# A change to a kernel

A Trainium2 kernel in Tile for eight cores. Each change is traced through the code before it is run; then its result is given, and at the end why.

## The inputs

From the reference program:

~~~python
kernel_name = 'mk_adj_resnorm_d1_adj_r2_d9d0b1'
_drawn_inputs = setup_float32
def setup_float32(seed: int=0):
    np.random.seed(seed)
    _w = jnp.asarray
    def _rec_inputs():
        import jax
        import jax.numpy as jnp
        _gk = jax.random.key(0)
        x = -0.0005207 + 1.001 * jax.random.normal(jax.random.fold_in(_gk, 1), (8192, 128), jnp.float32)
        _a = jax.random.bernoulli(jax.random.fold_in(_gk, 2), 0.000488281, (8192, 8192))
        _a = jnp.logical_or(_a, jnp.swapaxes(_a, -1, -2))
        _a = jnp.logical_or(_a, jnp.eye(8192, dtype=bool))
        _af = _a.astype(jnp.float32)
        adj = _af
        return (x, adj)
    x, adj = _rec_inputs()
    def _L0_gnn_setup():
        import jax, jax.numpy as jnp
        import numpy as np
        NEG_INF = -9000000000000000.0
        NEG_SLOPE = 0.2
        key = jax.random.key(0)
        k1, k2, k3, k4 = jax.random.split(key, 4)
        N, d_in, d_out = (4096, 128, 128)
        x = jax.random.normal(k1, (N, d_in), dtype=jnp.float32)
        adj = jax.random.randint(k2, (N, N), 0, 2).astype(jnp.float32)
        W = jax.random.normal(k3, (d_in, d_out), dtype=jnp.float32) * (1.0 / np.sqrt(d_in))
        a = jax.random.normal(k4, (2 * d_out,), dtype=jnp.float32) * (1.0 / np.sqrt(2 * d_out))
        return {'x': x, 'adj': adj, 'W': W, 'a': a}
    _L0_gnn_all = _L0_gnn_setup()
    _L0_gnn_in = {k: v for k, v in _L0_gnn_all.items() if k in ('W', 'a')}
    del _L0_gnn_all
    return {'x': x, 'adj': adj, 'L0_gnn_W': _L0_gnn_in['W'], 'L0_gnn_a': _L0_gnn_in['a']}
def setup_float32(seed=0):
    import zlib
    import numpy as np
    out = dict(_drawn_inputs(seed))
    spreads = {}
    factors = {}
    for name, (base, spread) in spreads.items():
        noise = np.random.default_rng([zlib.crc32(name.encode()), seed]).standard_normal(out[name].shape)
        drawn = base * np.exp(spread * noise) if base else spread * noise
        out[name] = jnp.asarray(drawn.astype(out[name].dtype))
    for name, factor in factors.items():
        out[name] = (out[name] * factor).astype(out[name].dtype)
    return out
def setup_inputs():
    return {k: jnp.asarray(v).astype(jnp.bfloat16) for k, v in setup_float32(0).items()}
~~~

## The kernel

This version passes the check below.

~~~python
from concourse import bass, mybir
from concourse.libnrt import PhysicalAddress, get_dma_mask_from_physical, logical_to_physical_core_id
BF = mybir.dt.bfloat16
F32 = mybir.dt.float32
Alu = mybir.AluOpType
Act = mybir.ActivationFunctionType
AX = mybir.AxisListType
ENG = mybir.EngineType
D = 128
R = 1024
RT = R // 128
U = 32
NP = 4
PC = 2
NO = RT // PC
LIM = 40.0
LOGK = -40.0
RCLAMP = 2.718281828 ** (0.8 * LIM + 0.5 + LOGK)
def input_shard_spec():
    return {"adj": (("core_a", "core_b", "hbm"), None), "x": (("core_a", "core_b", "hbm"), None)}
def kernel(tc, ins, outs):
    nc = tc.nc
    x, adj, W, a = ins["x"], ins["adj"], ins["L0_gnn_W"], ins["L0_gnn_a"]
    out = outs[0]
    SYNC = mybir.DependencyInfo(mybir.DependencyClass.Sync, mybir.DependencyReason.DATA)
    LAG = 4
    order = [(0, c) for c in range(LAG)]
    for c in range(LAG, 16):
        order += [(0, c), (1, c - LAG)]
    order += [(1, c) for c in range(16 - LAG, 16)]
    POOL_UNITS = {1, 3, 5, 7, 10, 12, 14, 17, 19, 21, 23}
    NBUF = 15
    with (
        tc.sbuf_pool(name="const", bufs=1) as cp,
        tc.sbuf_pool(name="adjp", bufs=NBUF) as ap_,
        tc.sbuf_pool(name="work", bufs=3) as wp,
        tc.psum_pool(name="psum", bufs=1) as pp,
        tc.manual_schedule(),
    ):
        def const(name, shape, dtype=F32):
            return cp.tile(shape, dtype, name=name)
        x_own = const("x_own", [128, RT, D], BF)
        w_sb = const("w_sb", [128, D], BF)
        a_sb = const("a_sb", [128, 2, D], BF)
        ident = const("ident", [128, 128], BF)
        ident_f = const("ident_f", [128, 128])
        zero = const("zero", [128, 512], BF)
        mhalf = const("mhalf", [128, PC])
        logk = const("logk", [128, 1])
        prod = const("prod", [128, 2, D])
        wa = const("wa", [128, 2])
        wa4 = const("wa4", [128, 4], BF)
        wlo = const("wlo", [128, 2])
        wsb = const("wsb", [128, 2, 128], BF)
        wmean = const("wmean", [128, 1])
        wc = const("wc", [128, D], BF)
        xT = [const(f"xT{al}", [128, 2, 64, 4], BF) for al in range(2)]
        xTn = [xT[n // 4][:].rearrange("d h q t -> d (h q t)")[:, n % 4 * 128:n % 4 * 128 + 128] for n in range(RT)]
        xTo = [xT[al][:].rearrange("d h q t -> d t (h q)") for al in range(2)]
        xw_own = [const(f"xw_own{k}", [128, 2, D], BF) for k in range(NP)]
        xw = const("xw", [128, NP, 8, 2, D], BF)
        t_own = const("t_own", [128, RT])
        c_own = const("c_own", [128, RT])
        tcol = const("tcol", [128, 8, RT])
        s_own = const("s_own", [128, RT])
        ts0 = const("ts0", [128, RT, 4])
        rb = const("rb", [128, 2, 2, 256], BF)
        b_col = const("b_col", [128, 8, RT])
        adjd = const("adjd", [128, RT], BF)
        ro = const("ro", [128, RT])
        bo = const("bo", [128, RT])
        nod = const("nod", [128, RT])
        dfix = const("dfix", [128, RT])
        dg = const("dg", [128, RT, 128], BF)
        rec = const("rec", [128, D + 1])
        every = const("every", [128, 8, RT, D], BF)
        y_all = const("y_all", [128, RT, D], BF)
        xc = const("xc", [128, RT, D])
        xs = const("xs", [128, RT])
        xm = const("xm", [128, RT])
        zs = const("zs", [128, RT, 2, 64])
        v = const("v", [128, RT, D])
        vj = const("vj", [128, PC, D], BF)
        ss = const("ss", [128, RT])
        rstd = const("rstd", [128, RT])
        rs = const("rs", [128, RT])
        nc.sync.dma_start(out=x_own[:].rearrange("p (a t) d -> p a t d", a=2), in_=x[:, :].rearrange("(a p t) d -> p a t d", a=2, t=4))
        nc.scalar.dma_start(out=w_sb[:], in_=W[:, :])
        nc.sync.dma_start(out=a_sb[:], in_=a[:].rearrange("(o k d) -> o k d", o=1, k=2).to_broadcast([128, 2, D]))
        adj_v = adj[:, :].rearrange("(a p t) (r k j) -> p a t k r j", a=2, t=4, r=8, k=NP)
        adj_t = []
        def load_adj(after=None):
            u = len(adj_t)
            at = ap_.tile([128, 4, 2, 256], BF, name="at")
            al, c = order[u]
            k, r = c // 4, c % 4 * 2
            ld = nc.sync.dma_start(out=at[:], in_=adj_v[:, al, :, k, r:r + 2, :])
            if after is not None:
                tc.add_manual_dep(ld.ins, after.ins.name, SYNC, reason="behind the exchange")
            adj_t.append(at)
        for _ in range(2):
            load_adj()
        pid = nc.sync.partition_id()
        nc.gpsimd.memset(ident[:], 1.0)
        nc.gpsimd.affine_select(out=ident[:], in_=ident[:], pattern=[[-1, 128]], compare_op=Alu.is_equal,
                                fill=0.0, base=0, channel_multiplier=1)
        nc.vector.memset(zero[:], 0.0)
        nc.vector.memset(logk[:], LOGK)
        nc.vector.memset(mhalf[:], -0.5)
        nc.vector.tensor_copy(ident_f[:], ident[:])
        zT = pp.tile([128, 2, 512], F32, name="zT")
        sc = zT[:, 0, 0:RT * 4].rearrange("p (n k) -> p n k", k=4)
        for _ in range(6):
            nc.tensor.matmul(zT[:, 1, :], zero[:, 0:128], zero[:], start=True, stop=True)
        nc.vector.tensor_tensor(prod[:], a_sb[:], w_sb[:].rearrange("p (o d) -> p o d", o=1).to_broadcast([128, 2, D]),
                                Alu.mult)
        nc.vector.tensor_reduce(out=wa[:], in_=prod[:], axis=AX.X, op=Alu.add)
        pt = pp.tile([128, 2, 8, 128], BF, name="pta", bufs=3)
        for h in range(2):
            for k in range(4):
                nc.tensor.transpose(pt[:, h, k, :], x_own[:, h * 4 + k, :], ident[:])
        nc.vector.tensor_copy(xTo[0], pt[:, 0, 0:4])
        nc.scalar.copy(xTo[1], pt[:, 1, 0:4])
        nc.vector.tensor_copy(wa4[:, 0:2], wa[:])
        nc.vector.tensor_tensor(wlo[:], wa[:], wa4[:, 0:2], Alu.subtract)
        nc.vector.tensor_copy(wa4[:, 2:4], wlo[:])
        for n in range(RT):
            nc.tensor.matmul(sc[:, n, :], xTn[n], wa4[:], start=True, stop=True)
        for k in range(2):
            nc.vector.tensor_scalar(wsb[:, k, :], zero[:, 0:128], wa4[:, 2 * k:2 * k + 1], None, Alu.add)
        nc.vector.tensor_reduce(out=wmean[:], in_=w_sb[:], axis=AX.X, op=Alu.add)
        nc.vector.tensor_copy(ts0[:], sc)
        t_inst = nc.vector.tensor_tensor(t_own[:], ts0[:, :, 1], ts0[:, :, 3], Alu.add)
        nc.vector.tensor_scalar(wmean[:], wmean[:], -1.0 / D, None, Alu.mult)
        nc.vector.tensor_scalar(wc[:], w_sb[:], wmean[:], None, Alu.add)
        nc.scalar.activation(c_own[:], t_own[:], Act.Exp, scale=0.2)
        pw = pp.tile([128, 2, 4, D], F32, name="pta", bufs=3)
        sbc = pp.tile([128, 2, 512], F32, name="pta", bufs=3)
        def mm_xw(n):
            nc.tensor.matmul(pw[:, n // 4, n % 4, :], xTn[n], wc[:], start=True, stop=True)
        mm_xw(0)
        mm_xw(1)
        for al in range(2):
            for h in range(2):
                for k in range(2):
                    nc.tensor.matmul(sbc[:, al, h * 256:(h + 1) * 256], wsb[:, k, :],
                                     xT[al][:, h].rearrange("d q t -> d t q"),
                                     start=k == 0, stop=k == 1)
        for n in range(2, RT):
            mm_xw(n)
        def evac_xw(k, engine):
            c = c_own[:, 2 * k:2 * k + 2]
            if engine is nc.vector:
                nc.vector.tensor_copy(xw_own[k][:, :, D - 1], c)
            else:
                nc.scalar.copy(xw_own[k][:, :, D - 1], c)
            for e in range(2):
                n = 2 * k + e
                src, dst = pw[:, n // 4, n % 4, 0:D - 1], xw_own[k][:, e, 0:D - 1]
                if engine is nc.vector:
                    last = nc.vector.tensor_scalar(dst, src, c[:, e:e + 1], None, Alu.mult)
                else:
                    last = nc.scalar.activation(dst, src, Act.Copy, scale=c[:, e:e + 1])
            return last
        e_inst = evac_xw(0, nc.vector)
        ccm = tc.collective(replica_groups=[list(range(8))], shared_outs=[tcol[:], xw[:], every[:]], sems=1 + NP + NO)
        cc = ccm.__enter__()
        inc = cc.remote_dma_broadcast_einops(tcol[:], t_own[:], remote_sem=cc.sems[0], repeat="R p f -> S p R f")
        def send_xw(k):
            inc = cc.remote_dma_broadcast_einops(
                xw[:, k].rearrange("p r e d -> p r (e d)"), xw_own[k][:].rearrange("p n d -> p (n d)"),
                remote_sem=cc.sems[1 + k], repeat="R p f -> S p R f")
            cc.wait_inc(cc.sems[1 + k], inc, acquire=[xw[:, k]])
        send_xw(0)
        cc.wait_inc(cc.sems[0], inc, acquire=[tcol[:]])
        for al in range(2):
            rba = rb[:, al].rearrange("p h f -> p (h f)")
            nc.scalar.activation(rba, sbc[:, al, :], Act.Exp, bias=logk[:], scale=-0.8)
            nc.vector.tensor_scalar(rba, rba, RCLAMP, None, Alu.min)
        nc.scalar.activation(b_col[:], tcol[:], Act.Exp, bias=logk[:], scale=0.8)
        evac_xw(1, nc.vector)
        evac_xw(2, nc.scalar)
        evac_xw(3, nc.scalar)
        nc.gpsimd.tensor_copy(rec[:, 0:D - 1], ident_f[:, 0:D - 1])
        nc.gpsimd.tensor_scalar(rec[:, D - 1:D], ident_f[:, D - 1:D], 1.0, None, Alu.subtract)
        nc.gpsimd.tensor_copy(rec[:, D:D + 1], ident_f[:, D - 1:D])
        jobs = [
            lambda: nc.vector.tensor_tensor(s_own[:], ts0[:, :, 0], ts0[:, :, 2], Alu.add),
            lambda: nc.scalar.activation(ro[:], s_own[:], Act.Exp, bias=logk[:], scale=-0.8),
            lambda: nc.scalar.activation(bo[:], t_own[:], Act.Exp, bias=logk[:], scale=0.8),
            lambda: nc.vector.tensor_scalar(ro[:], ro[:], RCLAMP, None, Alu.min),
            lambda: nc.vector.tensor_scalar(nod[:], adjd[:], 0.0, None, Alu.is_le),
            lambda: nc.vector.tensor_tensor(bo[:], bo[:], ro[:], Alu.max),
            lambda: nc.vector.tensor_tensor(dfix[:], bo[:], nod[:], Alu.mult),
        ]
        for n in range(RT):
            jobs.append(lambda n=n: nc.scalar.activation(dg[:, n, :], ident[:], Act.Copy, scale=dfix[:, n:n + 1]))
        for t in range(RT):
            jobs.append(lambda t=t: nc.scalar.activation(xc[:, t, :], x_own[:, t, :], Act.Copy, accum_out=xs[:, t:t + 1]))
        jobs.append(lambda: nc.scalar.mul(xm[:], xs[:], -1.0 / D))
        for t in range(RT):
            jobs.append(lambda t=t: nc.scalar.activation(xc[:, t, :], x_own[:, t, :], Act.Identity, bias=xm[:, t:t + 1]))
        pts, pTs, gts = {}, {}, {}
        def tile_of(c, e):
            return c // 4, c % 4 * 2 + e // 2, e % 2
        def stage_tr(u):
            at = adj_t[u]
            pt = pp.tile([128, 2, 4, 4, 64], BF, name="pta", bufs=3)
            for e in range(4):
                for t in range(4):
                    for h in range(2):
                        q = slice(h * 64, (h + 1) * 64)
                        nc.tensor.transpose(pt[:, h, e, t, :], at[q, t, e // 2, e % 2 * 128:e % 2 * 128 + 128], ident[q, q])
            pts[u] = pt
        def stage_g(u):
            al, c = order[u]
            if al:
                return
            gt = wp.tile([128, 2, 2, 4, 256], BF, name="gt", bufs=LAG + 2)
            for e in range(4):
                k, r, e2 = tile_of(c, e)
                n = 2 * k + e2
                nc.vector.tensor_scalar(gt[:, :, :, e, :].rearrange("p a h f -> p (a h) f"),
                                        rb[:].rearrange("p a h f -> p (a h) f"), b_col[:, r, n:n + 1], None, Alu.max)
            gts[c] = gt
        def stage_ew(u):
            al, c = order[u]
            pT = wp.tile([128, 2, 4, 256], BF, name="pT", bufs=7)
            g = gts[c][:, al].rearrange("p h e r -> p (h e r)")
            f = lambda ap: ap.rearrange("p h e r -> p (h e r)")
            pin = pts[u][:].rearrange("p h e t q -> p (h e t q)")
            if u in POOL_UNITS:
                av = wp.tile([128, 2048], BF, name="av", bufs=2)
                nc.scalar.activation(av[:], pin, Act.Sign)
                last = nc.gpsimd.tensor_tensor(f(pT[:]), av[:], g, Alu.mult)
            else:
                last = nc.vector.tensor_tensor(f(pT[:]), pin, g, Alu.min)
            pTs[u] = pT
            return last
        done = [0, 0]
        def stage_mm(u):
            al, c = order[u]
            for e in range(4):
                k, r, e2 = tile_of(c, e)
                nc.tensor.matmul(zT[:, al, :], xw[:, k, r, e2, :], pTs[u][:, :, e, :],
                                 start=(not done[al] and e == 0), stop=(done[al] == 15 and e == 3))
            done[al] += 1
            if done[al] == 12:
                for n in range(4 * al, 4 * al + 4):
                    h, q0 = n % 4 // 2, n % 2 * 32
                    z = zT[:, al, h * 256:(h + 1) * 256].rearrange("d (t q) -> d t q", q=64)
                    nc.tensor.matmul(
                        z[:, :, q0:q0 + 32], xw_own[n // 2][:, n % 2, :], dg[:, n, :].rearrange("k (q t) -> k t q", t=4),
                        start=False, stop=False, skip_group_check=True)
        out_v = out[:, :].rearrange("(r a p t) d -> p a r t d", r=8, a=2, t=4)
        def evac_z(al):
            t4 = slice(al * 4, al * 4 + 4)
            zv = zT[:, al, :].rearrange("p (h t q) -> p h t q", h=2, q=64)
            nc.scalar.copy(zs[:, t4, 0, :], zv[:, 0])
            nc.vector.tensor_copy(zs[:, t4, 1, :], zv[:, 1])
        def residual(c):
            ph = pp.tile([128, PC, 512], F32, name="pta", bufs=3)
            for k in range(PC):
                t = c * PC + k
                nc.tensor.matmul(ph[:, k, 0:D + 1], zs[:, t, :, :].rearrange("p h q -> p (h q)"), rec[:], start=True, stop=True)
            nc.vector.reciprocal(rs[:, c * PC:(c + 1) * PC], ph[:, :, D])
            for k in range(PC):
                t = c * PC + k
                nc.vector.scalar_tensor_tensor(v[:, t, :], ph[:, k, 0:D], rs[:, t:t + 1], xc[:, t, :], Alu.mult, Alu.add)
                nc.scalar.activation(vj[:, k, :], v[:, t, :], Act.Square, accum_out=ss[:, t:t + 1])
        def scale(c):
            ts_ = slice(c * PC, (c + 1) * PC)
            nc.gpsimd.tensor_scalar(rstd[:, ts_], ss[:, ts_], 1.0 / D, 1e-5, Alu.mult, Alu.add)
            nc.gpsimd.tensor_tensor(rstd[:, ts_], rstd[:, ts_], mhalf[:], Alu.pow)
        def finish(c):
            for k in range(PC):
                t = c * PC + k
                nc.vector.tensor_scalar(y_all[:, t, :], v[:, t, :], rstd[:, t:t + 1], None, Alu.mult)
        def to_rank0(cs):
            for arm in tc.SwitchCoreId([ENG.Pool, ENG.SP]):
                rank = arm.logical % 8
                first = arm.logical - rank
                node = arm.node_id_4
                dst = logical_to_physical_core_id(first, node)
                for c in cs:
                    ts_ = slice(c * PC, (c + 1) * PC)
                    al, t0 = c * PC // 4, c * PC % 4
                    sem = cc.sems[1 + NP + c]
                    if rank:
                        pa = PhysicalAddress.from_phys(dst, node_id=node)
                        cc.remote_dma(every[:, rank, ts_, :], y_all[:, ts_, :], remote_sem=sem, pid=pa.pnc, routing_id=pa.rid,
                                      dma_engine_mask=get_dma_mask_from_physical(int(arm) % 128, dst))
                    else:
                        inc = sum(bin(get_dma_mask_from_physical(logical_to_physical_core_id(first + r, node), dst)).count("1")
                                  for r in range(1, 8))
                        cc.wait_inc(sem, inc, acquire=[every[:, 1:8, ts_, :]])
                        nc.sync.dma_start(out=out_v[:, al, 0, t0:t0 + PC, :], in_=y_all[:, ts_, :])
                        nc.sync.dma_start(out=out_v[:, al, 1:8, t0:t0 + PC, :], in_=every[:, 1:8, ts_, :])
        load_adj(after=t_inst)
        nc.sync.dma_start(
            out=adjd[:], in_=adj[:, :].flatten()[bass.ds(pid * R, R, 8 * R + 1)].rearrange("(n p) -> p n", n=RT))
        for _ in range(2):
            load_adj()
        pieces = {3: 1, 7: 2, 12: 3}
        half = [lambda: (evac_z(0), residual(0), scale(0)), lambda: (residual(1), scale(1), finish(0)),
                lambda: (finish(1), to_rank0([0, 1]))]
        sched, evs = {}, {}
        for u in range(U):
            sched.setdefault(u // 2 + (3 if u in POOL_UNITS else 1), []).append(u)
        for b in range(U // 2 + 3):
            us = [u for u in (2 * b, 2 * b + 1) if u < U]
            for u in us:
                stage_tr(u)
            for u in sorted(us, key=lambda u: u not in POOL_UNITS) if b else []:
                stage_g(u)
            for u in sorted(us, key=lambda u: u not in POOL_UNITS) if b else us:
                if b == 0:
                    stage_g(u)
                evs[u] = stage_ew(u)
                if u in pieces:
                    send_xw(pieces[u])
                    load_adj(after=evs[u - 2])
            while len(adj_t) < min(U, [8, 8, 14, 14, 14, 20, 20][b] if b < 7 else U, 2 * b + 2 + NBUF):
                load_adj()
            if b >= 2:
                for _ in range(min(3, len(jobs))):
                    jobs.pop(0)()
            for u in sched.get(b, []):
                stage_mm(u)
            if done[0] == 16 and half:
                half.pop(0)()
        evac_z(1)
        residual(2)
        residual(3)
        scale(2)
        scale(3)
        finish(2)
        to_rank0([2])
        finish(3)
        to_rank0([3])
        ccm.__exit__(None, None, None)
~~~

## The check

Each version is built for the chip and then run in the instruction-level simulator with its race detector on. The run must end, and the outputs must be finite and agree with the reference within bounds. A version can fail by a data race, a semaphore race, a deadlock, NaN or inf, wrong values, a read of memory that it has not written, or a refusal by the build. The simulator fills memory that was never written with NaN and refuses most reads of bytes that still belong to an earlier tile. Tile gives a tile its slot at its first write; tiles of one tag take their slots in the order in which the code first writes them, while other ready work may be reordered; a deadlock over slots is found when the kernel is built.

## Change 1, to the kernel above

~~~diff
--- before.py
+++ after.py
@@ -28,8 +28,8 @@
     for c in range(LAG, 16):
         order += [(0, c), (1, c - LAG)]
     order += [(1, c) for c in range(16 - LAG, 16)]
-    POOL_UNITS = {1, 3, 5, 7, 10, 12, 14, 17, 19, 21, 23}
-    NBUF = 15
+    POOL_UNITS = {0, 3, 5, 7, 10, 12, 14, 17, 19, 21, 23}
+    NBUF = 14
     with (
         tc.sbuf_pool(name="const", bufs=1) as cp,
         tc.sbuf_pool(name="adjp", bufs=NBUF) as ap_,
@@ -66,6 +66,7 @@
         ts0 = const("ts0", [128, RT, 4])
         rb = const("rb", [128, 2, 2, 256], BF)
         b_col = const("b_col", [128, 8, RT])
+        nb_col = const("nb_col", [128, 8, RT])
         adjd = const("adjd", [128, RT], BF)
         ro = const("ro", [128, RT])
         bo = const("bo", [128, RT])
@@ -136,17 +137,17 @@
         nc.scalar.activation(c_own[:], t_own[:], Act.Exp, scale=0.2)
         pw = pp.tile([128, 2, 4, D], F32, name="pta", bufs=3)
         sbc = pp.tile([128, 2, 512], F32, name="pta", bufs=3)
+        def pw_of(n):
+            return zT[:, 1, n * 128:(n + 1) * 128] if n < 2 else pw[:, n // 4, n % 4, :]
         def mm_xw(n):
-            nc.tensor.matmul(pw[:, n // 4, n % 4, :], xTn[n], wc[:], start=True, stop=True)
-        mm_xw(0)
-        mm_xw(1)
+            nc.tensor.matmul(pw_of(n), xTn[n], wc[:], start=True, stop=True)
         for al in range(2):
             for h in range(2):
                 for k in range(2):
                     nc.tensor.matmul(sbc[:, al, h * 256:(h + 1) * 256], wsb[:, k, :],
                                      xT[al][:, h].rearrange("d q t -> d t q"),
                                      start=k == 0, stop=k == 1)
-        for n in range(2, RT):
+        for n in range(RT):
             mm_xw(n)
         def evac_xw(k, engine):
             c = c_own[:, 2 * k:2 * k + 2]
@@ -156,7 +157,7 @@
                 nc.scalar.copy(xw_own[k][:, :, D - 1], c)
             for e in range(2):
                 n = 2 * k + e
-                src, dst = pw[:, n // 4, n % 4, 0:D - 1], xw_own[k][:, e, 0:D - 1]
+                src, dst = pw_of(n)[:, 0:D - 1], xw_own[k][:, e, 0:D - 1]
                 if engine is nc.vector:
                     last = nc.vector.tensor_scalar(dst, src, c[:, e:e + 1], None, Alu.mult)
                 else:
@@ -177,10 +178,11 @@
             rba = rb[:, al].rearrange("p h f -> p (h f)")
             nc.scalar.activation(rba, sbc[:, al, :], Act.Exp, bias=logk[:], scale=-0.8)
             nc.vector.tensor_scalar(rba, rba, RCLAMP, None, Alu.min)
+        evac_xw(1, nc.vector)
+        evac_xw(2, nc.vector)
+        evac_xw(3, nc.vector)
         nc.scalar.activation(b_col[:], tcol[:], Act.Exp, bias=logk[:], scale=0.8)
-        evac_xw(1, nc.vector)
-        evac_xw(2, nc.scalar)
-        evac_xw(3, nc.scalar)
+        nc.scalar.activation(nb_col[:], b_col[:], Act.Copy, scale=-1.0)
         nc.gpsimd.tensor_copy(rec[:, 0:D - 1], ident_f[:, 0:D - 1])
         nc.gpsimd.tensor_scalar(rec[:, D - 1:D], ident_f[:, D - 1:D], 1.0, None, Alu.subtract)
         nc.gpsimd.tensor_copy(rec[:, D:D + 1], ident_f[:, D - 1:D])
@@ -217,12 +219,20 @@
             if al:
                 return
             gt = wp.tile([128, 2, 2, 4, 256], BF, name="gt", bufs=LAG + 2)
+            gts[c] = gt
             for e in range(4):
                 k, r, e2 = tile_of(c, e)
                 n = 2 * k + e2
+                if c < LAG:
+                    nc.vector.tensor_scalar(gt[:, 0, :, e, :], rb[:, 0], b_col[:, r, n:n + 1], None, Alu.max)
+                    gjobs.append(lambda r=r, n=n: dif.append(wp.tile([128, 2, 256], F32, name="dif", bufs=2)) or
+                                 nc.scalar.activation(dif[-1][:], rb[:, 1], Act.Relu, bias=nb_col[:, r, n:n + 1]))
+                    gjobs.append(lambda r=r, n=n, e=e: nc.scalar.activation(
+                        gt[:, 1, :, e, :], dif[-1][:], Act.Identity, bias=b_col[:, r, n:n + 1]))
+                    continue
                 nc.vector.tensor_scalar(gt[:, :, :, e, :].rearrange("p a h f -> p (a h) f"),
                                         rb[:].rearrange("p a h f -> p (a h) f"), b_col[:, r, n:n + 1], None, Alu.max)
-            gts[c] = gt
+        gjobs, dif = [], []
         def stage_ew(u):
             al, c = order[u]
             pT = wp.tile([128, 2, 4, 256], BF, name="pT", bufs=7)
@@ -297,10 +307,10 @@
                         nc.sync.dma_start(out=out_v[:, al, 0, t0:t0 + PC, :], in_=y_all[:, ts_, :])
                         nc.sync.dma_start(out=out_v[:, al, 1:8, t0:t0 + PC, :], in_=every[:, 1:8, ts_, :])
         load_adj(after=t_inst)
+        load_adj(after=e_inst)
         nc.sync.dma_start(
             out=adjd[:], in_=adj[:, :].flatten()[bass.ds(pid * R, R, 8 * R + 1)].rearrange("(n p) -> p n", n=RT))
-        for _ in range(2):
-            load_adj()
+        load_adj()
         pieces = {3: 1, 7: 2, 12: 3}
         half = [lambda: (evac_z(0), residual(0), scale(0)), lambda: (residual(1), scale(1), finish(0)),
                 lambda: (finish(1), to_rank0([0, 1]))]
@@ -322,7 +332,10 @@
                     load_adj(after=evs[u - 2])
             while len(adj_t) < min(U, [8, 8, 14, 14, 14, 20, 20][b] if b < 7 else U, 2 * b + 2 + NBUF):
                 load_adj()
-            if b >= 2:
+            for _ in range(5 if b < 2 else 8):
+                if gjobs:
+                    gjobs.pop(0)()
+            if b >= 3:
                 for _ in range(min(3, len(jobs))):
                     jobs.pop(0)()
             for u in sched.get(b, []):
~~~

### Trace

1. The diff, hunk by hunk.
 - `POOL_UNITS` swaps unit 1 for unit 0, and `NBUF` goes from 15 to 14 (`at` slots of 4096 bytes).
 - New const `nb_col`, [128, 8, RT] F32.
 - `pw_of(n)` puts n = 0, 1 into `zT[:, 1, 0:256]`. The `sbc` matmuls now come before all `mm_xw`.
 - `evac_xw` reads `pw_of(n)`.
 - All of `evac_xw(1..3)` is on VectorE, ahead of `b_col`. `nb_col` is written after `b_col`.
 - `stage_g` for c < 4 writes only `gt[:, 0]` at once. `gt[:, 1]` is queued in `gjobs`, through a new tag `dif` (2 slots, F32).
 - One load gains `after=e_inst`; the loose loads go from two to one.
 - The main loop pops 5 or 8 `gjobs` per trip, and `jobs` start at b = 3.

2. PSUM: does zT bank 1 clash? The warm-up matmuls fill it, then `mm_xw(0)` and `mm_xw(1)` write columns 0:128 and 128:256, each `start=True, stop=True`. A start clears the bank's written bits but not its data, as the Trainium skill's PSUM page states, and neither group is added to later, so both products survive. `evac_xw(0, nc.vector)` reads them. The next writer is the first al = 1 `stage_mm`, with `start=(not done[al] and e == 0)`, after that read through Tile's tracking of `zT`. `sc` lies in bank 0. This closes.

3. Tag `pta` has three slots of two banks. First writes now run: transposed x, `sbc`, `pw` (by `mm_xw(2)`), then `pts[0]`, `pts[1]`, `pts[2]`. `pts[0]` needs the `xTo` copies done, `pts[1]` the two `rb` activations, `pts[2]` the vector `evac_xw(3)`. All are written ahead of the loop and none waits on the loop's transposes. `pts[3]` needs unit 0's `Sign` on ScalarE, which sits in b = 0 after `nb_col`. No cycle appears.

4. Space. Consts sum to 64060 bytes with `nb_col` (256). `at` is 14 * 4096 = 57344, `gt` 6 * 8192 = 49152, `pT` 7 * 4096 = 28672, `av` 8192, `dif` 2 * 2048 = 4096. The total is 211516, and rounding small tiles to 32 bytes adds about 200. The Trainium skill's SBUF page gives about 208 KiB usable, 212992 bytes. The growth over the old kernel is 256 bytes, and it fits.

5. Loads. Before the loop there are 2 + 1 + 1 + 1 = 5, as before (2 + 1 + 2). `e_inst` is the last VectorE instruction of `evac_xw(0)`, which waits on no load of `adj`. The cap `2 * b + 2 + NBUF` is 16 at b = 0 against a limit of 8, and 30 at b = 7; load 29 reuses unit 15's slot, whose transposes are issued in that same b = 7. This closes.

6. Operands. `nb_col` is `-b_col`, written on ScalarE before any job uses it. The jobs compute `Relu(rb - b)` into `dif[-1]` and then `Identity(dif + b)`, which is max(rb, b). Jobs come in pairs in queue order, so the second reads the tile that the first appended, even where a pop limit of 5 splits a pair: the next job popped is the partner. The bias is a [128, 1] pointer and the memories are SBUF, which ScalarE may read and write.

7. Pool change. Unit 0 moves to `sched[3]` and unit 1 to `sched[1]`. The first al = 0 matmul is then unit 1's, and it takes `start` because `done[0]` is 0. The `pT` tags are written in order 0, 1, 3, 2, 5, 4, 7, 6. If unit 6's tile wants unit 0's slot, it waits for mm(0) in b = 3, and PE reaches that after the transposes of units 6 and 7, whose slots depend only on earlier `stage_ew`. No cycle.

8. Question: is `gt[:, 1]` complete before the al = 1 units read it? `order` by index: 0 to 3 are (0,0) to (0,3); 4 (0,4), 5 (1,0), 6 (0,5), 7 (1,1), 8 (0,6), 9 (1,2), 10 (0,7), 11 (1,3). Every c < 4 queues 4 * 2 = 8 jobs.
 In b = 0, `stage_g(0)` then `stage_g(1)` give jobs 0-7 for c = 0 and 8-15 for c = 1. In b = 1 the order is `sorted(us, key=lambda u: u not in POOL_UNITS)`. Unit 3 is in the set and unit 2 is not, so `stage_g(3)` runs first: jobs 16-23 belong to c = 3 and 24-31 to c = 2.

9. Pops stand after `stage_ew` in each trip: `for _ in range(5 if b < 2 else 8)`. Cumulative counts at trip ends are 5, 10, 18, 26, 32.
 - Unit 5, (1,0), b = 2: needs jobs 0-7; 10 are out. Good.
 - Unit 7, (1,1), b = 3: needs 8-15; 18 are out. Good.
 - Unit 9, (1,2), b = 4: needs 24-31; only 0-25 are out. Jobs 26-31 follow at the end of b = 4.
 - Unit 11, (1,3), b = 5: needs 16-23; done.

10. Following unit 9. `g = gts[c][:, al]` reads all four e of `gts[2][:, 1]`. Jobs 24 and 25 wrote only e = 0. For e = 1, 2, 3 the writes come later in the code, so Tile records them as writes after this read and orders them behind it; nothing makes the read wait for them. Unit 9 is not in `POOL_UNITS`, so the read is `nc.vector.tensor_tensor(f(pT[:]), pin, g, Alu.min)`.
 Does the slot hold something from before? `gt` has `LAG + 2` = 6 slots, and c = 0 to 5 take the six fresh ones; c = 2 is among the first six. Its bytes for `[1, :, 1:4, :]` were never written, by `stage_g` or by any earlier tile. `stage_g(2)` took the `c < LAG` branch with `continue`, so the full-width max is skipped.

11. Could reordering rescue it? No: the dependency is fixed by code order, read first and write second. It happens on every schedule.

12. The remaining places, `jobs` starting at b = 3 and their use: 7 + 8 + 8 + 1 + 8 = 32 jobs at three per trip end at b = 13. `dg` is complete after 15 jobs, b = 7, before `done` reaches 12. `xc` is first read in `residual(0)`, after `done[0] == 16`. Unit 29 is the last al = 0? Index 26 is (0,15), in b = 13, and its matmul is in b = 14; the jobs are out by then.

13. Weighing. PSUM reuse, slots, space and semaphores close. The certain fault is unit 9 reading three quarters of `gts[2][:, 1]`, uninitialised, because the pool-first sort queues c = 3 ahead of c = 2 while c = 2 is needed first. The forecast is a read of memory that was never written.

Verdict before the run: it reads memory that it has not written, or goes out of bounds (chance of passing: 4 in 100).

### Result

The version read memory that it had not written, or went out of bounds.

~~~text
concourse.bass_interp.WorkerFailure: Worker process crashed during simulation: 1 (exit code 1), 2 (exit code 1), 3 (exit code 1), 4 (exit code 1), 5 (exit code 1), 6 (exit code 1), 7 (exit code 1), 8 (exit code 1)
Worker 1 raised RuntimeError: Attempt to read data for sbuf tensor gt_430 (id: 71) accessed memory that's partially uninitialized
(The other workers' errors are in this exception's `raised`, and on stderr.)
~~~

## Trying a fix

Step 10 found it: the uninitialized bytes of `gt_430` are most likely `gts[2][:, 1, :, 1:4, :]`, read by unit 9. Unit 3's `stage_g` queues ahead of unit 2's. The repair must queue c = 2 first, in line with use, leaving the pop counts alone.

~~~diff
--- before.py
+++ after.py
@@ -322,5 +322,5 @@
             for u in us:
                 stage_tr(u)
-            for u in sorted(us, key=lambda u: u not in POOL_UNITS) if b else []:
+            for u in us if b else []:
                 stage_g(u)
             for u in sorted(us, key=lambda u: u not in POOL_UNITS) if b else us:
~~~

Now jobs 16-23 fill c = 2 and 24-31 fill c = 3. The trips end at 26 jobs for b = 3 and 32 for b = 4, so units 9 and 11 read complete tiles. Only b = 1 has two al = 0 units, so no other `gt` order moves; `stage_ew` keeps its pool-first sort. Space and slot counts are unchanged. A later race or value fault hidden by the early crash is the remaining risk. Chance of passing: 88 in 100.

The patched version passed the check.

The run confirms the reorder in the simulator, though the patched version was not run on a chip. The patch cures the fault and gives up Pool-first `stage_g` in b = 1. "Only `b = 1` has two al = 0 units" is false: b = 0 has units 0 and 1, in a loop left alone. Nor "must" c = 2 come first: eight pops in b = 0 and 1 give 32 by b = 3.

## Why change 1 failed

Outside a `tile_critical` section, Tile orders a read and a write of the same bytes of a tile by the order in which the code issues them, so a write issued after a read of those bytes is held behind that read and, with no run-time loop around them as here, can never feed it. Before the change `stage_g` wrote the full width of `gt` at once, ahead of any reader, so the Pool-first sort was harmless. A chip (not run) would take whatever SBUF held for those weights, so the code shows harm there too.

The trace in hindsight. Steps 8 to 10 decided it, and they hold: the queue order, the pop totals and the six fresh `gt` slots. Recounted, the `order` indices, the space sum of 211516 bytes and the 32 `jobs` ending at b = 13 hold as well. The pass of the patched version, which keeps the `zT` reuse, the `pta` order, `NBUF` of 14 and unit 0's move, supports the closings of steps 2 to 7 in the build and the simulator only. No second fault showed, and no step leaned on left-out lines.

To carry over. When a change defers writes into a queue drained a few per trip, count the drained jobs against each reader's trip, using the order in which the queue is really filled, such as after a Pool-first sort, rather than the index order.
